# Cross-attention over selected context tokens followed by a top-2 mixture-of-experts layer

A Trainium2 kernel in raw Bass, and a series of changes to it. Each change is traced through the code, then its result is given.

The kernel loops over two batches of eight 128-row tiles: it projects normalised rows, picks context tokens by their scores, runs softmax attention in two halves per batch and adds the result to `X`. Each half is normalised again into `xn2`, stored to DRAM as `xn2_rows` and routed by an eight-expert router. The vector and tensor engines then sort 4,096 row-expert pairs into 39 blocks of 128 rows; the pool queue gathers each block's rows, the tensor engine applies the chosen expert's `W1` and `W2`, and a last loop gathers two expert rows per input row and combines them. SBUF tiles are allocated once and several are reused under other names, such as `xg = xn2` and `ya = on`, and PSUM is one tile of eight banks addressed by hand. Order between engines and DMAs comes from explicit semaphores, whose wait values are constants or computed from loop indices, and from a `pool.drain()` ahead of each indirect DMA.

## The inputs

The reference program's inputs, by name, type and shape:

~~~text
x: float32 [2, 1024, 256]
ctx_1024: float32 [2, 77, 256]
L0_xattn_Wq: float32 [256, 256]
L0_xattn_Wkv: float32 [32, 256]
L0_xattn_Wc: float32 [256, 256]
L0_ffn_w1: float32 [8, 1024, 256]
L0_ffn_w2: float32 [8, 256, 512]
L0_ffn_router_w: float32 [8, 256]
~~~

## The kernel

This version passes the check below.

~~~python
from contextlib import ExitStack
import concourse.bass as bass
from concourse import mybir
F32 = mybir.dt.float32
F32R = mybir.dt.float32r
F16 = mybir.dt.float16
BF16 = mybir.dt.bfloat16
I32 = mybir.dt.int32
U32 = mybir.dt.uint32
ALU = mybir.AluOpType
ACT = mybir.ActivationFunctionType
AX = mybir.AxisListType
ds = bass.ds
P = 128
D = 256
DC = D // P
B = 2
S = 1024
TB = S // P
T = B * TB
HT = TB // 2
NK = 77
H = 16
DH = D // H
NP = H // 2
HS = P // 2
UH = DH + 1
WG = D + NK
E = 8
FI = 512
FC = FI // P
BLK = 2 * S * B // P + E - 1
GR = 3
SCALE = 0.25
MASK = -1e30
EPS = 1e-5
assert BLK % GR == 0 and DH ** -0.5 == SCALE
HI_A, LO_A, ONE, HI_B = 0, DH, 2 * DH, 3 * DH
def build(nc, x, ctxT, Wq, WqT, WkvT, WcT, routerT, w1T, w2T, out):
    xn2_rows = nc.dram_tensor("xn2_rows", [T * P, D], F32).ap()
    y_rows = nc.dram_tensor("y_rows", [BLK * P, D], F32).ap()
    with ExitStack() as ctx:
        def sb(name, shape, dt=F32):
            return ctx.enter_context(nc.sbuf_tensor(name, shape, dt))
        def sem(name):
            return ctx.enter_context(nc.semaphore(name))
        ps = ctx.enter_context(nc.psum_tensor("ps", [P, 8, 512], F32))
        iota_f = sb("iota_f", [P, P])
        iota_p = sb("iota_p", [P, 1])
        iota_h = sb("iota_h", [P, P], F16)
        blk_h = sb("blk_h", [P, BLK], F16)
        blk_f = sb("blk_f", [P, BLK])
        tok_h = sb("tok_h", [P, T], F16)
        k128 = sb("k128", [P, T])
        desc = sb("desc", [P, NK], BF16)
        desc_e = sb("desc_e", [P, E])
        lt8 = sb("lt8", [P, E, E])
        ident = sb("ident", [P, P])
        tri = sb("tri", [P, P], BF16)
        ones = sb("ones", [P, P], BF16)
        sel_e = sb("sel_e", [P, 1])
        sel_o = sb("sel_o", [P, 1])
        neg = sb("neg", [P, H], F32R)
        half = sb("half", [P, T])
        X = sb("X", [P, T, D])
        CT = sb("CT", [P, DC, B * NK])
        WQ = sb("WQ", [P, DC, D])
        WGT = sb("WGT", [P, B, DC, WG])
        WKV = sb("WKV", [P, DC, 2 * DH])
        WC = sb("WC", [P, DC, D])
        RT = sb("RT", [P, DC, E])
        ks = sb("ks", [NK, B, 2, P])
        mvb = sb("mvb", [NK, B, DH])
        bd0 = sb("bd0", [P, B, 2 * NK])
        bd = sb("bd", [P, 2 * NK], F32R)
        vc = sb("vc", [NK, UH])
        cc = sb("cc", [NK, 1])
        bias = sb("bias", [P, NK])
        st = sb("st", [P, T, 6])
        mv = sb("mv", [P, T, 2])
        rs = sb("rs", [P, T])
        qs = sb("qs", [P, 2, H, HS])
        qT = sb("qT", [P, NP, S], F32R)
        m1 = sb("m1", [P, TB])
        m2 = sb("m2", [P, TB])
        eqw = sb("eqw", [P, TB, NK], BF16)
        oh = sb("oh", [P, TB, NK], BF16)
        mx = sb("mx", [P, 2, (HT - 1) * H + P])
        mT = sb("mT", [P, 2, 512], F32R)
        pT = sb("pT", [P, 4, 512])
        rden = sb("rden", [P, HT, H])
        on = sb("on", [P, HT, D])
        oT = sb("oT", [P, HT, DC, P])
        st2 = sb("st2", [P, HT, 6])
        mv2 = sb("mv2", [P, HT, 2])
        rs2 = sb("rs2", [P, HT])
        xn2 = sb("xn2", [P, HT, D])
        rl = sb("rl", [P, T, E])
        r1 = sb("r1", [P, T])
        r2 = sb("r2", [P, T])
        f1 = sb("f1", [P, T])
        f2 = sb("f2", [P, T])
        eq = sb("eq", [P, T, E])
        o1 = sb("o1", [P, T, E])
        o2 = sb("o2", [P, T, E])
        lm = sb("lm", [P, T, E])
        ex = sb("ex", [P, T, E])
        sme = sb("sme", [P, T])
        wt = sb("wt", [P, 2, T])
        cnt = sb("cnt", [P, T, E], BF16)
        ce = sb("ce", [P, E, T])
        nb = sb("nb", [P, E])
        cum = sb("cum", [P, E, E])
        end = sb("end", [P, E])
        base = sb("base", [P, E])
        slf = sb("slf", [P, T, E])
        pick = sb("pick", [P, T, E])
        slot = sb("slot", [P, 2, T])
        sloti = sb("sloti", [P, 2 * T], I32)
        bki = sb("bki", [P, 2 * T], I32)
        rmi = sb("rmi", [P, 2 * T], I32)
        bkh = sb("bkh", [P, 2 * T], F16)
        rmf = sb("rmf", [P, 2 * T])
        asel = sb("asel", [P, 4, P], F16)
        ebf = sb("ebf", [P, BLK])
        eb = sb("eb", [P, BLK], I32)
        idx = sb("idx", [P, BLK], U32)
        W1 = sb("W1", [P, E, DC, 2 * FI])
        W2 = sb("W2", [P, E, FC, D])
        ixs = [sb(f"ixs{j}", [P, 1], U32) for j in range(GR)]
        six = [sb(f"six{j}", [P, 1], U32) for j in range(4)]
        pT1 = pT[:].rearrange("p n q -> p (n q)")
        sc = pT1[:, 0:TB * NK].rearrange("p (t n) -> p t n", n=NK)
        nh = 2 * T * BLK // 2
        bsel = pT1[:, 0:nh].bitcast(F16).rearrange("p (t b) -> p t b", b=BLK)
        bval = pT1[:, nh:2 * nh].bitcast(F16).rearrange("p (t b) -> p t b", b=BLK)
        ebc = pT1[:, 2 * nh:2 * nh + BLK * E].rearrange("p (b e) -> p b e", e=E)
        yT = pT1[:, 0:FI].rearrange("p (c q) -> p c q", c=FC)
        xn = on
        xT = oT
        qs1 = qs[:].rearrange("p s h w -> p (s h w)")
        xg = xn2
        xgT = qs1[:, 0:D].rearrange("p (c q) -> p c q", c=DC)
        sg = qs1[:, D:D + FI]
        yb = qs1[:, D + FI:D + 2 * FI]
        ob = oT[:].rearrange("p t c q -> p t (c q)")
        ya = on
        acc = WQ
        x_in = [sem(f"x_in{i}") for i in range(B)]
        wts_in = sem("wts_in")
        expw_in = sem("expw_in")
        iotas = sem("iotas")
        consts = sem("consts")
        ln_st = sem("ln_st")
        ln_mv = sem("ln_mv")
        ln_v = sem("ln_v")
        ln_r = sem("ln_r")
        g_mm = sem("g_mm")
        g_out = sem("g_out")
        kv_mm = sem("kv_mm")
        ks_hi = sem("ks_hi")
        ks_ok = sem("ks_ok")
        ks_tr = sem("ks_tr")
        bd0_ok = sem("bd0_ok")
        xn_ok = sem("xn_ok")
        x_tr = sem("x_tr")
        xT_ok = sem("xT_ok")
        q_mm = sem("q_mm")
        q_hi = sem("q_hi")
        q_lo = sem("q_lo")
        sc_ok = sem("sc_ok")
        q_tr = sem("q_tr")
        qTa_ok = sem("qTa_ok")
        qTb_ok = sem("qTb_ok")
        am = sem("am")
        oh_ok = sem("oh_ok")
        cnt_mm = sem("cnt_mm")
        cnt_ok = sem("cnt_ok")
        bd_ok = sem("bd_ok")
        l1_mm = sem("l1_mm")
        mx_ok = sem("mx_ok")
        mx_tr = sem("mx_tr")
        mT_ok = sem("mT_ok")
        l2_mm = sem("l2_mm")
        ex_ok = sem("ex_ok")
        pv_mm = sem("pv_mm")
        rd_ok = sem("rd_ok")
        on_ok = sem("on_ok")
        o_tr = sem("o_tr")
        oT_ok = sem("oT_ok")
        wc_mm = sem("wc_mm")
        x2_ok = sem("x2_ok")
        st2_ok = sem("st2_ok")
        mv2_ok = sem("mv2_ok")
        v2_ok = sem("v2_ok")
        rs2_ok = sem("rs2_ok")
        xn2_ok = sem("xn2_ok")
        xn2_out = sem("xn2_out")
        x2_tr = sem("x2_tr")
        x2T_ok = sem("x2T_ok")
        r_mm = sem("r_mm")
        rl_ok = sem("rl_ok")
        rt = sem("rt")
        lm_ok = sem("lm_ok")
        exr_ok = sem("exr_ok")
        cnt_b = sem("cnt_b")
        pre_mm = sem("pre_mm")
        asel_ok = sem("asel_ok")
        asel_used = sem("asel_used")
        idx_ok = sem("idx_ok")
        eb_ok = sem("eb_ok")
        six_ok = sem("six_ok")
        ix_ok = sem("ix_ok")
        g_in = [sem(f"g_in{j}") for j in range(GR)]
        gx_tr = sem("gx_tr")
        gxT_ok = sem("gxT_ok")
        h_mm = sem("h_mm")
        sg_ok = sem("sg_ok")
        y_ok = sem("y_ok")
        y_tr = sem("y_tr")
        yT_ok = sem("yT_ok")
        o_mm = sem("o_mm")
        ob_ok = sem("ob_ok")
        ob_out = [sem(f"ob_out{j}") for j in range(GR)]
        y_in = [sem(f"y_in{j}") for j in range(4)]
        acc_a = sem("acc_a")
        acc_ok = sem("acc_ok")
        out_st = [sem(f"out_st{j}") for j in range(2)]
        block = ctx.enter_context(nc.Block())
        @block.sync
        def _(sp):
            sp.dma_start(X[:, 0:TB, :], x[0:S, :].rearrange("(t p) d -> p t d", p=P)).then_inc(x_in[0], 16)
            sp.dma_start(CT[:], ctxT.rearrange("(c p) n -> p c n", p=P)).then_inc(wts_in, 16)
            sp.dma_start(WQ[:], Wq.rearrange("(c p) n -> p c n", p=P)).then_inc(wts_in, 16)
            sp.dma_start(WKV[:], WkvT.rearrange("(c p) n -> p c n", p=P)).then_inc(wts_in, 16)
            for b in range(B):
                sp.dma_start(WGT[:, b, :, 0:D], WqT.rearrange("(c p) n -> p c n", p=P)).then_inc(wts_in, 16)
            sp.dma_start(WC[:], WcT.rearrange("(c p) n -> p c n", p=P)).then_inc(wts_in, 16)
            sp.dma_start(RT[:], routerT.rearrange("(c p) n -> p c n", p=P)).then_inc(wts_in, 16)
            sp.dma_start(X[:, TB:T, :], x[S:2 * S, :].rearrange("(t p) d -> p t d", p=P)).then_inc(x_in[1], 16)
            for e in range(E):
                sp.dma_start(W1[:, e], w1T[e].rearrange("(c p) n -> p c n", p=P)).then_inc(expw_in, 16)
                sp.dma_start(W2[:, e], w2T[e].rearrange("(c p) n -> p c n", p=P)).then_inc(expw_in, 16)
            with sp.Fori(0, B) as b:
                for s in range(2):
                    sp.wait_ge(xn2_ok, b * 8 + (4 * s + 4))
                    sp.dma_start(xn2_rows[ds(b * S + s * HT * P, HT * P), :].rearrange("(t p) d -> p t d", p=P),
                                 xn2[:]).then_inc(xn2_out, 16)
            with sp.Fori(0, BLK // GR) as i:
                for j in range(GR):
                    sp.wait_ge(ob_ok, i * GR + (j + 1))
                    sp.dma_start(y_rows[ds(i * (GR * P) + j * P, P), :], ob[:, j, :]).then_inc(ob_out[j], 16)
            with sp.Fori(0, T // 2) as i:
                for j in range(2):
                    sp.wait_ge(acc_ok, i * 2 + (j + 1))
                    sp.dma_start(out[ds(i * (2 * P) + j * P, P), :], acc[:, j, :]).then_inc(out_st[j], 16)
            for j in range(2):
                sp.wait_ge(out_st[j], 16 * (T // 2))
        @block.gpsimd
        def _(pool):
            def iota(t, pattern, mult=0, start=0):
                pool.iota(t, pattern=pattern, base=start, channel_multiplier=mult,
                          allow_small_or_imprecise_dtypes=True).then_inc(iotas, 1)
            iota(iota_f[:], [[1, P]])
            iota(iota_p[:], [[0, 1]], 1)
            iota(iota_h[:], [[1, P]])
            iota(blk_h[:], [[1, BLK]])
            iota(blk_f[:], [[1, BLK]])
            iota(tok_h[:], [[P, T]], 1)
            iota(k128[:], [[P, T]])
            iota(desc[:], [[-1, NK]], 0, NK)
            iota(desc_e[:], [[-1, E]], 0, E)
            iota(cum[:], [[1, E], [-1, E]])
            pool.memset(half[:], -0.5).then_inc(iotas, 1)
            pool.wait_ge(iotas, 11)
            pool.wait_ge(ln_v, 1)
            pool.tensor_tensor(rs[:], rs[:], half[:], ALU.pow).then_inc(ln_r, 1)
            with pool.Fori(0, B) as b:
                for s in range(2):
                    pool.wait_ge(v2_ok, b * 2 + (s + 1))
                    pool.tensor_tensor(rs2[:], rs2[:], half[:, 0:HT], ALU.pow).then_inc(rs2_ok, 1)
            pool.wait_ge(idx_ok, 1)
            pool.wait_ge(xn2_out, 16 * 2 * B)
            def gather(i, first):
                for j in range(GR):
                    b = i * GR + j
                    if not first:
                        pool.wait_ge(g_in[j], i * 16)
                        pool.wait_ge(gx_tr, b - (GR - 1))
                    pool.tensor_copy(ixs[j][:], idx[:, ds(b, 1)])
                    pool.drain()
                    pool.indirect_dma_start(out=xg[:, j, :], out_offset=None, in_=xn2_rows,
                                            in_offset=bass.IndirectOffsetOnAxis(ap=ixs[j][:, 0:1], axis=0)
                                            ).then_inc(g_in[j], 16)
            gather(0, True)
            with pool.Fori(1, BLK // GR) as i:
                gather(i, False)
            for j in range(GR):
                pool.wait_ge(ob_out[j], 16 * (BLK // GR))
            def collect(i, first):
                for j in range(2):
                    t = i * 2 + j
                    for k in range(2):
                        n = 2 * j + k
                        if not first:
                            pool.wait_ge(y_in[n], i * 16)
                            pool.wait_ge(acc_ok, t - 1)
                        pool.tensor_copy(six[n][:], sloti[:, ds(t + k * T, 1)].bitcast(U32))
                        pool.drain()
                        pool.indirect_dma_start(out=ya[:, n, :], out_offset=None, in_=y_rows,
                                                in_offset=bass.IndirectOffsetOnAxis(ap=six[n][:, 0:1], axis=0)
                                                ).then_inc(y_in[n], 16)
            collect(0, True)
            with pool.Fori(1, T // 2) as i:
                collect(i, False)
        @block.scalar
        def _(act):
            act.wait_ge(wts_in, 16 * 7)
            act.wait_ge(g_mm, 1)
            for b in range(B):
                act.copy(WGT[:, b, :, D:WG],
                         ps[:, 0, 0:2 * B * NK].rearrange("p (c b n) -> p c b n", c=DC, b=B)[:, :, b, :]
                         ).then_inc(g_out, 1)
            act.wait_ge(ks_tr, 1)
            act.copy(bd0[:], ps[:, 2, 0:4 * P].rearrange("p (b n) -> p b n", b=2 * B)[:, :, 0:NK]
                     .rearrange("p (b o) n -> p b o n", b=B)).then_inc(bd0_ok, 1)
            with act.Fori(0, B) as b:
                for t in range(TB + 1):
                    if t < TB:
                        act.wait_ge(x_tr, b * TB + (t + 1))
                        act.copy(xT[:, t % 2], ps[:, 0, 0:D].rearrange("p (c q) -> p c q", c=DC)).then_inc(xT_ok, 1)
                    if t >= 1:
                        u = t - 1
                        act.wait_ge(q_mm, b * TB + (u + 1))
                        act.copy(qs[:, u % 2].rearrange("p h (c w) -> p h c w", w=DH)[:, :, 0:4:3, :].bitcast(F32R),
                                 ps[:, 1 + u % 2, 0:D].rearrange("p (h w) -> p h w", w=DH).unsqueeze(2)
                                 .broadcast_to([P, H, 2, DH])).then_inc(q_hi, 1)
                    if t >= 2:
                        u = t - 2
                        act.wait_ge(q_tr, b * 2 * TB + (2 * u + 1))
                        act.copy(qT[:, 0:4, u * P:(u + 1) * P],
                                 ps[:, 3 + 2 * (u % 2), :].rearrange("p (n q) -> p n q", q=P)).then_inc(qTa_ok, 1)
                act.wait_ge(q_tr, b * 2 * TB + (2 * TB - 1))
                act.copy(qT[:, 0:4, (TB - 1) * P:TB * P],
                         ps[:, 3 + 2 * ((TB - 1) % 2), :].rearrange("p (n q) -> p n q", q=P)).then_inc(qTa_ok, 1)
                for s in range(2):
                    act.wait_ge(mx_tr, b * 2 + (s + 1))
                    act.copy(mT[:, s, :], ps[:, 7, :]).then_inc(mT_ok, 1)
                for s in range(2):
                    for h in range(H):
                        n = s * H + h
                        act.wait_ge(l2_mm, b * 2 * H + (n + 1))
                        if n >= 4:
                            act.wait_ge(pv_mm, b * 2 * H + (n - 3))
                        act.activation(pT[0:NK, n % 4, :], ps[0:NK, n % 3, :], ACT.Exp).then_inc(ex_ok, 1)
                    for g in range(2):
                        act.wait_ge(o_tr, b * 4 + (2 * s + g + 1))
                        act.copy(oT[:, 2 * g:2 * g + 2].rearrange("p t c q -> p (t c q)"), ps[:, g, :]
                                 ).then_inc(oT_ok, 1)
                    for g in range(2):
                        act.wait_ge(x2_tr, b * 4 + (2 * s + g + 1))
                        act.copy(oT[:, 2 * g:2 * g + 2].rearrange("p t c q -> p (t c q)"), ps[:, g, :]
                                 ).then_inc(x2T_ok, 1)
            act.wait_ge(lm_ok, 1)
            act.activation(ex[:], lm[:], ACT.Exp).then_inc(exr_ok, 1)
            def step(i, first):
                for j in range(GR):
                    b = i * GR + j
                    act.wait_ge(gx_tr, b + 1)
                    act.copy(xgT[:].rearrange("p c q -> p (c q)"), ps[:, 2, 0:D]).then_inc(gxT_ok, 1)
                    if not (first and j == 0):
                        store(b - 1, (j - 1) % GR, i if j else i - 1, first)
                    act.wait_ge(h_mm, b + 1)
                    act.activation(sg[:], ps[:, 0, :], ACT.Silu).then_inc(sg_ok, 1)
            def store(b, j, i, first):
                act.wait_ge(o_mm, b + 1)
                if not first:
                    act.wait_ge(ob_out[j], i * 16)
                act.copy(ob[:, j, :], ps[:, 4, 0:D]).then_inc(ob_ok, 1)
            step(0, True)
            with act.Fori(1, BLK // GR) as i:
                step(i, False)
            store(BLK - 1, GR - 1, BLK // GR - 1, False)
        @block.vector
        def _(dve):
            dve.wait_ge(iotas, 11)
            dve.tensor_scalar(ident[:], iota_f[:], iota_p[:, 0:1], None, ALU.is_equal).then_inc(consts, 1)
            dve.tensor_scalar(tri[:], iota_f[:], iota_p[:, 0:1], None, ALU.is_gt).then_inc(consts, 1)
            dve.memset(ones[:], 1.0).then_inc(consts, 1)
            dve.tensor_scalar(sel_e[:], iota_p[:], float(ONE), None, ALU.is_equal).then_inc(consts, 1)
            dve.tensor_scalar(sel_o[:], iota_p[:], float(HS + ONE), None, ALU.is_equal).then_inc(consts, 1)
            dve.tensor_scalar(neg[:], iota_f[:, 0:H], iota_p[:, 0:1], -1.0, ALU.is_equal, ALU.mult).then_inc(consts, 1)
            dve.tensor_scalar(lt8[:], cum[:], 0.0, None, ALU.is_ge).then_inc(consts, 1)
            dve.memset(ks[:], 0.0).then_inc(consts, 1)
            dve.memset(qs[:], 0.0).then_inc(consts, 1)
            dve.memset(mx[:], 0.0).then_inc(consts, 1)
            dve.wait_ge(consts, 10)
            dve.memset(qs[:, :, :, ONE:ONE + 1], 1.0).then_inc(consts, 1)
            for b in range(B):
                dve.wait_ge(x_in[b], 16)
                for t in range(TB):
                    dve.bn_stats(st[:, b * TB + t, :], X[:, b * TB + t, :]).then_inc(ln_st, 1)
            for t in range(T):
                if t % TB == 0:
                    dve.wait_ge(ln_st, T if t else TB)
                dve.bn_aggr(mv[:, t, :], st[:, t, :]).then_inc(ln_mv, 1)
            dve.wait_ge(ln_mv, T)
            dve.tensor_scalar(rs[:], mv[:, :, 1], EPS, None, ALU.add).then_inc(ln_v, 1)
            dve.wait_ge(kv_mm, 1)
            kv = ps[0:NK, 1, 0:B * 2 * DH].rearrange("p (b n) -> p b n", b=B)
            for b in range(B):
                for o in range(2):
                    for at in (HI_A, LO_A):
                        dve.tensor_scalar(ks[:, b, o, o * HS + at:o * HS + at + DH].bitcast(F32R),
                                          kv[:, b, 0:DH], SCALE, None, ALU.mult).then_inc(ks_hi, 1)
            dve.tensor_copy(mvb[:], kv[:, :, DH:2 * DH]).then_inc(ks_ok, 1)
            dve.wait_ge(ks_hi, 4 * B)
            for b in range(B):
                for o in range(2):
                    dve.scalar_tensor_tensor(ks[:, b, o, o * HS + HI_B:o * HS + HI_B + DH], kv[:, b, 0:DH], SCALE,
                                             ks[:, b, o, o * HS:o * HS + DH], ALU.mult, ALU.subtract
                                             ).then_inc(ks_ok, 1)
            dve.wait_ge(ln_r, 1)
            dve.wait_ge(bd0_ok, 1)
            dve.wait_ge(consts, 11)
            with dve.Fori(0, B) as b:
                for t in range(TB + 2):
                    if t < TB:
                        if t >= 2:
                            dve.wait_ge(x_tr, b * TB + (t - 1))
                        dve.tensor_scalar(xn[:, t % 2, :], X[:, ds(b * TB + t, 1), :].rearrange("p a d -> p (a d)"),
                                          mv[:, ds(b * TB + t, 1), 0], rs[:, ds(b * TB + t, 1)],
                                          ALU.subtract, ALU.mult).then_inc(xn_ok, 1)
                    if 1 <= t <= TB:
                        u = t - 1
                        dve.wait_ge(q_hi, b * TB + (u + 1))
                        qv = qs[:, u % 2]
                        dve.tensor_tensor(qv[:, :, LO_A:LO_A + DH],
                                          ps[:, 1 + u % 2, 0:D].rearrange("p (h w) -> p h w", w=DH),
                                          qv[:, :, HI_A:HI_A + DH], ALU.subtract).then_inc(q_lo, 1)
                        dve.tensor_copy(sc[:, u, :], ps[:, 1 + u % 2, D:WG]).then_inc(sc_ok, 1)
                    if t >= 2:
                        u = t - 2
                        dve.wait_ge(q_tr, b * 2 * TB + (2 * u + 2))
                        dve.tensor_copy(qT[:, 4:8, u * P:(u + 1) * P],
                                        ps[:, 4 + 2 * (u % 2), :].rearrange("p (n q) -> p n q", q=P)
                                        ).then_inc(qTb_ok, 1)
                dve.wait_ge(sc_ok, b * TB + TB)
                dve.tensor_reduce(m1[:], sc[:], AX.X, ALU.max).then_inc(am, 1)
                dve.wait_ge(am, b * 4 + 1)
                dve.tensor_tensor(eqw[:], sc[:], m1[:].unsqueeze(2).broadcast_to([P, TB, NK]), ALU.is_equal
                                  ).then_inc(am, 1)
                dve.wait_ge(am, b * 4 + 2)
                dve.tensor_tensor(eqw[:], eqw[:], desc[:].unsqueeze(1).broadcast_to([P, TB, NK]), ALU.mult
                                  ).then_inc(am, 1)
                dve.wait_ge(am, b * 4 + 3)
                dve.tensor_reduce(m2[:], eqw[:], AX.X, ALU.max).then_inc(am, 1)
                dve.wait_ge(am, b * 4 + 4)
                dve.tensor_tensor(oh[:], eqw[:], m2[:].unsqueeze(2).broadcast_to([P, TB, NK]), ALU.is_equal
                                  ).then_inc(oh_ok, 1)
                dve.wait_ge(cnt_mm, b + 1)
                dve.tensor_scalar(bias[:], ps[:, 0, 0:NK], 0.5, MASK, ALU.is_lt, ALU.mult).then_inc(cnt_ok, 1)
                dve.tensor_copy(cc[:], ps[0:NK, 7, 0:1]).then_inc(cnt_ok, 1)
                dve.wait_ge(cnt_ok, b * 2 + 2)
                for o, sel in enumerate((sel_e, sel_o)):
                    dve.scalar_tensor_tensor(bd[:, o * NK:(o + 1) * NK], bias[:], sel[:, 0:1],
                                             bd0[:, ds(b, 1), o * NK:(o + 1) * NK].rearrange("p a n -> p (a n)"),
                                             ALU.mult, ALU.add).then_inc(bd_ok, 1)
                dve.tensor_scalar(vc[:, 0:DH], mvb[:, ds(b, 1), :].rearrange("p a n -> p (a n)"), cc[:, 0:1], None,
                                  ALU.mult).then_inc(bd_ok, 1)
                dve.tensor_copy(vc[:, DH:UH], cc[:]).then_inc(bd_ok, 1)
                for u in range(2 * TB):
                    t, g = divmod(u, 2)
                    k = 1 + 2 * (u % 3)
                    dve.wait_ge(l1_mm, b * 2 * TB + (u + 1))
                    dve.tensor_reduce(mx[:, t // HT, (t % HT) * H + g * 8:(t % HT) * H + g * 8 + 8],
                                      ps[:, k:k + 2, 0:4 * NK].rearrange("p k (h n) -> p k h n", n=NK),
                                      AX.X, ALU.max).then_inc(mx_ok, 1)
                for s in range(2):
                    dve.wait_ge(pv_mm, b * 2 * H + (s + 1) * H)
                    for i in range(HT):
                        dve.reciprocal(rden[:, i, :], ps[:, 3 + i, 0:H * UH].rearrange("p (h w) -> p h w", w=UH)[:, :, DH]
                                       ).then_inc(rd_ok, 1)
                    for i in range(HT):
                        dve.wait_ge(rd_ok, b * 8 + (4 * s + i + 1))
                        dve.tensor_tensor(on[:, i, :].rearrange("p (h w) -> p h w", w=DH),
                                          ps[:, 3 + i, 0:H * UH].rearrange("p (h w) -> p h w", w=UH)[:, :, 0:DH],
                                          rden[:, i, :].unsqueeze(2).broadcast_to([P, H, DH]), ALU.mult
                                          ).then_inc(on_ok, 1)
                    for g in range(2):
                        dve.wait_ge(wc_mm, b * 4 + (2 * s + g + 1))
                        xv = X[:, ds(b * TB + (4 * s + 2 * g), 2), :]
                        dve.tensor_tensor(xv, xv, ps[:, (2, 7)[g], :].rearrange("p (t d) -> p t d", d=D), ALU.add
                                          ).then_inc(x2_ok, 1)
                    dve.wait_ge(ln_r, 1)
                    dve.wait_ge(x2_ok, b * 4 + (2 * s + 2))
                    for i in range(HT):
                        dve.bn_stats(st2[:, i, :], X[:, ds(b * TB + (4 * s + i), 1), :].rearrange("p a d -> p (a d)")
                                     ).then_inc(st2_ok, 1)
                    for i in range(HT):
                        dve.wait_ge(ln_r, 1)
                        dve.wait_ge(st2_ok, b * 8 + (4 * s + i + 1))
                        dve.bn_aggr(mv2[:, i, :], st2[:, i, :]).then_inc(mv2_ok, 1)
                    dve.wait_ge(mv2_ok, b * 8 + (4 * s + 4))
                    dve.tensor_scalar(rs2[:], mv2[:, :, 1], EPS, None, ALU.add).then_inc(v2_ok, 1)
                    dve.wait_ge(rs2_ok, b * 2 + (s + 1))
                    dve.wait_ge(xn2_out, b * 32 + 16 * s)
                    for i in range(HT):
                        dve.tensor_scalar(xn2[:, i, :], X[:, ds(b * TB + (4 * s + i), 1), :].rearrange("p a d -> p (a d)"),
                                          mv2[:, i, 0:1], rs2[:, i:i + 1], ALU.subtract, ALU.mult).then_inc(xn2_ok, 1)
                    dve.wait_ge(r_mm, b * 2 + (s + 1))
                    dve.tensor_copy(rl[:, ds(b * TB + 4 * s, HT), :], ps[:, 2, 0:HT * E].rearrange("p (t e) -> p t e", e=E)
                                    ).then_inc(rl_ok, 1)
            links = [0]
            def link(ins):
                links[0] += 1
                ins.then_inc(rt, 1)
                dve.wait_ge(rt, links[0])
            def wide(a):
                return a.unsqueeze(2).broadcast_to([P, T, E])
            dve.wait_ge(rl_ok, 2 * B)
            dese = desc_e[:].unsqueeze(1).broadcast_to([P, T, E])
            link(dve.tensor_reduce(r1[:], rl[:], AX.X, ALU.max))
            dve.tensor_tensor(lm[:], rl[:], wide(r1[:]), ALU.subtract).then_inc(lm_ok, 1)
            link(dve.tensor_tensor(eq[:], rl[:], wide(r1[:]), ALU.is_equal))
            link(dve.tensor_tensor(eq[:], eq[:], dese, ALU.mult))
            link(dve.tensor_reduce(f1[:], eq[:], AX.X, ALU.max))
            link(dve.tensor_tensor(o1[:], eq[:], wide(f1[:]), ALU.is_equal))
            link(dve.scalar_tensor_tensor(rl[:], o1[:], -1e38, rl[:], ALU.mult, ALU.add))
            link(dve.tensor_reduce(r2[:], rl[:], AX.X, ALU.max))
            link(dve.tensor_tensor(eq[:], rl[:], wide(r2[:]), ALU.is_equal))
            link(dve.tensor_tensor(eq[:], eq[:], dese, ALU.mult))
            link(dve.tensor_reduce(f2[:], eq[:], AX.X, ALU.max))
            link(dve.tensor_tensor(o2[:], eq[:], wide(f2[:]), ALU.is_equal))
            dve.tensor_tensor(cnt[:], o1[:], o2[:], ALU.add).then_inc(cnt_b, 1)
            dve.wait_ge(exr_ok, 1)
            link(dve.tensor_reduce(sme[:], ex[:], AX.X, ALU.add))
            link(dve.reciprocal(wt[:, 0, :], sme[:]))
            link(dve.tensor_tensor(ex[:], ex[:], o2[:], ALU.mult))
            link(dve.tensor_reduce(sme[:], ex[:], AX.X, ALU.add))
            link(dve.tensor_tensor(wt[:, 1, :], sme[:], wt[:, 0, :], ALU.mult))
            dve.wait_ge(pre_mm, 1)
            link(dve.tensor_tensor(ce[:], ps[:, 1, 0:E].unsqueeze(2).broadcast_to([P, E, T]),
                                   k128[:].unsqueeze(1).broadcast_to([P, E, T]), ALU.is_gt))
            link(dve.tensor_reduce(nb[:], ce[:], AX.X, ALU.add))
            link(dve.tensor_tensor(cum[:], lt8[:], nb[:].unsqueeze(1).broadcast_to([P, E, E]), ALU.mult))
            link(dve.tensor_reduce(end[:], cum[:], AX.X, ALU.add))
            link(dve.tensor_tensor(base[:], end[:], nb[:], ALU.subtract))
            link(dve.tensor_scalar(base[:], base[:], float(P), None, ALU.mult))
            link(dve.tensor_tensor(slf[:], ps[:, 0, 0:T * E].rearrange("p (t e) -> p t e", e=E),
                                   base[:].unsqueeze(1).broadcast_to([P, T, E]), ALU.add))
            for k, o in enumerate((o1, o2)):
                link(dve.tensor_tensor(pick[:], slf[:], o[:], ALU.mult))
                link(dve.tensor_reduce(slot[:, k, :], pick[:], AX.X, ALU.add))
            link(dve.tensor_copy(sloti[:], slot[:].rearrange("p k t -> p (k t)")))
            link(dve.tensor_scalar(bki[:], sloti[:], 7, None, ALU.logical_shift_right))
            link(dve.tensor_scalar(rmi[:], sloti[:], P - 1, None, ALU.bitwise_and))
            link(dve.tensor_copy(bkh[:], bki[:]))
            link(dve.tensor_copy(rmf[:], rmi[:]))
            link(dve.tensor_tensor(bsel[:], blk_h[:].unsqueeze(1).broadcast_to([P, 2 * T, BLK]),
                                   bkh[:].unsqueeze(2).broadcast_to([P, 2 * T, BLK]), ALU.is_equal))
            for k in range(2):
                link(dve.tensor_tensor(bval[:, k * T:(k + 1) * T, :], bsel[:, k * T:(k + 1) * T, :],
                                       tok_h[:].unsqueeze(2).broadcast_to([P, T, BLK]), ALU.mult))
            def spread(i, first):
                for j in range(4):
                    if not first:
                        dve.wait_ge(asel_used, i * 4 + (j - 3))
                    dve.tensor_scalar(asel[:, j, :], iota_h[:], rmf[:, ds(i * 4 + j, 1)], None, ALU.is_equal
                                      ).then_inc(asel_ok, 1)
            spread(0, True)
            with dve.Fori(1, 2 * T // 4) as i:
                spread(i, False)
            link(dve.tensor_tensor(ebc[:], blk_f[:].unsqueeze(2).broadcast_to([P, BLK, E]),
                                   end[:].unsqueeze(1).broadcast_to([P, BLK, E]), ALU.is_ge))
            link(dve.tensor_reduce(ebf[:], ebc[:], AX.X, ALU.add))
            dve.tensor_scalar(eb[:], ebf[:], float(E - 1), None, ALU.min).then_inc(eb_ok, 1)
            dve.wait_ge(asel_used, 2 * T)
            dve.tensor_copy(idx[:], ps[:, 2, 0:BLK]).then_inc(idx_ok, 1)
            def step(i):
                for j in range(GR):
                    b = i * GR + j
                    dve.wait_ge(sg_ok, b + 1)
                    dve.tensor_tensor(yb[:], sg[:], ps[:, 1, :], ALU.mult).then_inc(y_ok, 1)
                    dve.wait_ge(y_tr, b + 1)
                    dve.tensor_copy(yT[:].rearrange("p c q -> p (c q)"), ps[:, 3, :]).then_inc(yT_ok, 1)
            with dve.Fori(0, BLK // GR) as i:
                step(i)
            def combine(i, first):
                for j in range(2):
                    t = i * 2 + j
                    if not first:
                        dve.wait_ge(out_st[j], i * 16)
                    dve.wait_ge(y_in[2 * j], i * 16 + 16)
                    dve.scalar_tensor_tensor(acc[:, j, :], ya[:, 2 * j, :], wt[:, 0, ds(t, 1)],
                                             X[:, ds(t, 1), :].rearrange("p a d -> p (a d)"), ALU.mult, ALU.add
                                             ).then_inc(acc_a, 1)
                    dve.wait_ge(y_in[2 * j + 1], i * 16 + 16)
                    dve.wait_ge(acc_a, t + 1)
                    dve.scalar_tensor_tensor(acc[:, j, :], ya[:, 2 * j + 1, :], wt[:, 1, ds(t, 1)], acc[:, j, :],
                                             ALU.mult, ALU.add).then_inc(acc_ok, 1)
            combine(0, True)
            with dve.Fori(1, T // 2) as i:
                combine(i, False)
        @block.tensor
        def _(pe):
            pe.wait_ge(wts_in, 16 * 7)
            for c in range(DC):
                for k in range(DC):
                    mm = pe.matmul(ps[:, 0, c * B * NK:(c + 1) * B * NK], WQ[:, k, c * P:(c + 1) * P], CT[:, k, :],
                                   start=(k == 0), stop=(k == DC - 1))
            mm.then_inc(g_mm, 1)
            for b in range(B):
                for k in range(DC):
                    mm = pe.matmul(ps[0:NK, 1, b * 2 * DH:(b + 1) * 2 * DH], CT[:, k, b * NK:(b + 1) * NK], WKV[:, k, :],
                                   start=(k == 0), stop=(k == DC - 1))
            mm.then_inc(kv_mm, 1)
            pe.wait_ge(consts, 11)
            pe.wait_ge(ks_ok, 2 * B + 1)
            for n in range(2 * B):
                mm = pe.transpose(ps[:, 2, n * P:n * P + NK], ks[:, n // 2, n % 2, :], ident[0:NK, 0:NK])
            mm.then_inc(ks_tr, 1)
            pe.wait_ge(g_out, B)
            pe.wait_ge(bd0_ok, 1)
            with pe.Fori(0, B) as b:
                def turn_x(t):
                    pe.wait_ge(xn_ok, b * TB + (t + 1))
                    for c in range(DC):
                        mm = pe.transpose(ps[:, 0, c * P:(c + 1) * P], xn[:, t % 2, c * P:(c + 1) * P], ident[:])
                    mm.then_inc(x_tr, 1)
                def project(t):
                    pe.wait_ge(xT_ok, b * TB + (t + 1))
                    if t >= 2:
                        pe.wait_ge(sc_ok, b * TB + (t - 1))
                    for c in range(DC):
                        mm = pe.matmul(ps[:, 1 + t % 2, 0:WG], xT[:, t % 2, c, :],
                                       WGT[:, ds(b, 1), c, :].rearrange("p a n -> p (a n)"),
                                       start=(c == 0), stop=(c == DC - 1))
                    mm.then_inc(q_mm, 1)
                def turn_q(t):
                    pe.wait_ge(q_lo, b * TB + (t + 1))
                    if t >= 2:
                        pe.wait_ge(qTa_ok, b * TB + (t - 1))
                        pe.wait_ge(qTb_ok, b * TB + (t - 1))
                    for g in range(2):
                        for n in range(4):
                            a = 2 * (4 * g + n)
                            mm = pe.transpose(ps[:, 3 + 2 * (t % 2) + g, n * P:(n + 1) * P],
                                              qs[:, t % 2, a:a + 2, :].rearrange("p h w -> p (h w)"), ident[:])
                        mm.then_inc(q_tr, 1)
                pe.wait_ge(rl_ok, b * 2)
                turn_x(0)
                for t in range(TB):
                    project(t)
                    if t + 1 < TB:
                        turn_x(t + 1)
                    turn_q(t)
                pe.wait_ge(oh_ok, b + 1)
                for t in range(TB):
                    pe.matmul(ps[:, 0, 0:NK], ones[:], oh[:, t, :], start=(t == 0), stop=(t == TB - 1))
                for t in range(TB):
                    mm = pe.matmul(ps[0:NK, 7, 0:1], oh[:, t, :], ones[:, 0:1], start=(t == 0), stop=(t == TB - 1))
                mm.then_inc(cnt_mm, 1)
                pe.wait_ge(bd_ok, b * 4 + 4)
                pe.wait_ge(qTa_ok, b * TB + TB)
                pe.wait_ge(qTb_ok, b * TB + TB)
                for u in range(2 * TB):
                    t, g = divmod(u, 2)
                    k = 1 + 2 * (u % 3)
                    if u >= 3:
                        pe.wait_ge(mx_ok, b * 2 * TB + (u - 2))
                    for n in range(4):
                        mm = pe.matmul(ps[:, k + n // 2, (n % 2) * 2 * NK:(n % 2 + 1) * 2 * NK],
                                       qT[:, 4 * g + n, t * P:(t + 1) * P], bd[:], start=True, stop=True)
                    mm.then_inc(l1_mm, 1)
                for s in range(2):
                    pe.wait_ge(mx_ok, b * 2 * TB + (TB * (s + 1)))
                    if s == 1:
                        pe.wait_ge(mT_ok, b * 2 + 1)
                    for i in range(HT):
                        mm = pe.transpose(ps[:, 7, i * P:(i + 1) * P], mx[:, s, i * H:i * H + P], ident[:])
                    mm.then_inc(mx_tr, 1)
                pe.wait_ge(mx_ok, b * 2 * TB + 2 * TB)
                def logits(n):
                    s, h = divmod(n, H)
                    if n >= 3:
                        pe.wait_ge(ex_ok, b * 2 * H + (n - 2))
                    pe.matmul(ps[0:NK, n % 3, :], bd[:, (h % 2) * NK:(h % 2 + 1) * NK],
                              qT[:, h // 2, s * 512:(s + 1) * 512], start=True, stop=False)
                    pe.matmul(ps[0:NK, n % 3, :], neg[:, h:h + 1].broadcast_to([P, NK]), mT[:, s, :], start=False, stop=True
                              ).then_inc(l2_mm, 1)
                def sums(n):
                    s, h = divmod(n, H)
                    pe.wait_ge(ex_ok, b * 2 * H + (n + 1))
                    for i in range(HT):
                        mm = pe.matmul(ps[:, 3 + i, h * UH:(h + 1) * UH], pT[0:NK, n % 4, i * P:(i + 1) * P], vc[:],
                                       start=True, stop=True)
                    mm.then_inc(pv_mm, 1)
                for s in range(2):
                    pe.wait_ge(mT_ok, b * 2 + (s + 1))
                    for h in range(2):
                        logits(s * H + h)
                    for h in range(H):
                        if h + 2 < H:
                            logits(s * H + h + 2)
                        sums(s * H + h)
                    for g in range(2):
                        for i in range(2 * g, 2 * g + 2):
                            pe.wait_ge(on_ok, b * 8 + (4 * s + i + 1))
                            for c in range(DC):
                                mm = pe.transpose(ps[:, g, ((i % 2) * DC + c) * P:((i % 2) * DC + c + 1) * P],
                                                  on[:, i, c * P:(c + 1) * P], ident[:])
                        mm.then_inc(o_tr, 1)
                    for g in range(2):
                        pe.wait_ge(oT_ok, b * 4 + (2 * s + g + 1))
                        for i in range(2 * g, 2 * g + 2):
                            for c in range(DC):
                                mm = pe.matmul(ps[:, (2, 7)[g], (i % 2) * D:(i % 2 + 1) * D], oT[:, i, c, :], WC[:, c, :],
                                               start=(c == 0), stop=(c == DC - 1))
                        mm.then_inc(wc_mm, 1)
                    for g in range(2):
                        for i in range(2 * g, 2 * g + 2):
                            pe.wait_ge(xn2_ok, b * 8 + (4 * s + i + 1))
                            for c in range(DC):
                                mm = pe.transpose(ps[:, g, ((i % 2) * DC + c) * P:((i % 2) * DC + c + 1) * P],
                                                  xn2[:, i, c * P:(c + 1) * P], ident[:])
                        mm.then_inc(x2_tr, 1)
                    for g in range(2):
                        pe.wait_ge(x2T_ok, b * 4 + (2 * s + g + 1))
                        for i in range(2 * g, 2 * g + 2):
                            for c in range(DC):
                                mm = pe.matmul(ps[:, 2, i * E:(i + 1) * E], oT[:, i, c, :], RT[:, c, :],
                                               start=(c == 0), stop=(c == DC - 1))
                    mm.then_inc(r_mm, 1)
                    pe.wait_ge(rl_ok, b * 2 + (s + 1))
            pe.wait_ge(cnt_b, 1)
            pe.matmul(ps[:, 0, 0:T * E], tri[:], cnt[:].rearrange("p t e -> p (t e)"), start=True, stop=False)
            for t in range(T - 1):
                pe.matmul(ps[:, 0, (t + 1) * E:T * E].rearrange("p (t e) -> p t e", e=E), ones[:],
                          cnt[:, t, :].unsqueeze(1).broadcast_to([P, T - 1 - t, E]), start=False, stop=(t == T - 2))
            for t in range(T):
                mm = pe.matmul(ps[:, 1, 0:E], ones[:], cnt[:, t, :], start=(t == 0), stop=(t == T - 1))
            mm.then_inc(pre_mm, 1)
            for n in range(2 * T):
                pe.wait_ge(asel_ok, n + 1)
                pe.matmul(ps[:, 2, 0:BLK], asel[:, n % 4, :], bval[:, n, :], start=(n == 0), stop=(n == 2 * T - 1)
                          ).then_inc(asel_used, 1)
            pe.wait_ge(expw_in, 16 * 2 * E)
            pe.wait_ge(eb_ok, 1)
            pe.wait_ge(idx_ok, 1)
            def turn_rows(j, value):
                pe.wait_ge(g_in[j], value)
                for c in range(DC):
                    mm = pe.transpose(ps[:, 2, c * P:(c + 1) * P], xg[:, j, c * P:(c + 1) * P], ident[:])
                mm.then_inc(gx_tr, 1)
            def inner(b, e):
                pe.wait_ge(gxT_ok, b + 1)
                for f in range(2):
                    for c in range(DC):
                        mm = pe.matmul(ps[:, f, :], xgT[:, c, :],
                                       W1[:, ds(e, 1), c, f * FI:(f + 1) * FI].rearrange("p a n -> p (a n)"),
                                       start=(c == 0), stop=(c == DC - 1))
                mm.then_inc(h_mm, 1)
            def outer(b, e):
                pe.wait_ge(yT_ok, b + 1)
                for c in range(FC):
                    mm = pe.matmul(ps[:, 4, 0:D], yT[:, c, :], W2[:, ds(e, 1), c, :].rearrange("p a n -> p (a n)"),
                                   start=(c == 0), stop=(c == FC - 1))
                mm.then_inc(o_mm, 1)
            def turn_y(b):
                pe.wait_ge(y_ok, b + 1)
                for c in range(FC):
                    mm = pe.transpose(ps[:, 3, c * P:(c + 1) * P], yb[:, c * P:(c + 1) * P], ident[:])
                mm.then_inc(y_tr, 1)
            def expert(b):
                return pe.value_load(eb[0:1, ds(b, 1)], min_val=0, max_val=E - 1)
            def step(i, first, last):
                for j in range(GR):
                    b = i * GR + j
                    inner(b, expert(b))
                    if not (last and j == GR - 1):
                        turn_rows((j + 1) % GR, i * 16 + (16 if j < GR - 1 else 32))
                    if not (first and j == 0):
                        e = expert(b - 1)
                        if not (first and j == 1):
                            pe.wait_ge(ob_ok, b - 1)
                        outer(b - 1, e)
                    turn_y(b)
            turn_rows(0, 16)
            step(0, True, False)
            with pe.Fori(1, BLK // GR - 1) as i:
                step(i, False, False)
            step(BLK // GR - 1, False, True)
            e = expert(BLK - 1)
            pe.wait_ge(ob_ok, BLK - 1)
            outer(BLK - 1, e)
def kernel(x, ctx_1024, L0_xattn_Wq, L0_xattn_Wkv, L0_xattn_Wc, L0_ffn_w1, L0_ffn_w2, L0_ffn_router_w):
    import numpy as np
    from concourse import bacc
    from concourse.bass_utils import run_bass_kernel_spmd
    nc = bacc.Bacc("TRN2", target_bir_lowering=False, num_devices=1)
    laid = {
        "x": np.asarray(x).reshape(B * S, D),
        "ctxT": np.asarray(ctx_1024).reshape(B * NK, D).T,
        "Wq": np.asarray(L0_xattn_Wq),
        "WqT": np.asarray(L0_xattn_Wq).T,
        "WkvT": np.asarray(L0_xattn_Wkv).T,
        "WcT": np.asarray(L0_xattn_Wc).T,
        "routerT": np.asarray(L0_ffn_router_w).T,
        "w1T": np.asarray(L0_ffn_w1).transpose(0, 2, 1),
        "w2T": np.asarray(L0_ffn_w2).transpose(0, 2, 1),
    }
    arrays, args = {}, {}
    for name, a in laid.items():
        arrays[f"in_{name}"] = np.ascontiguousarray(a)
        args[name] = nc.dram_tensor(f"in_{name}", a.shape, mybir.dt.from_np(a.dtype), kind="ExternalInput").ap()
    args["out"] = nc.dram_tensor("out_x", [B * S, D], F32, kind="ExternalOutput").ap()
    build(nc, **args)
    r = run_bass_kernel_spmd(nc, [arrays], core_ids=[0])
    return r.results[0]["out_x"].reshape(B, S, D)
~~~

## The check

Each version is built for the chip and then run in the instruction-level simulator with its race detector on. The run must end, and the outputs must be finite and agree with the reference within bounds. A version can fail by a data race (a PSUM bank conflict among them), a semaphore race, a deadlock, NaN or inf, wrong values, a read of memory that it has not written, or a refusal by the build. The simulator fills memory that was never written with NaN and refuses most reads of bytes that still belong to an earlier tile.

## Change 1, to the kernel above

~~~diff
--- before.py
+++ after.py
@@ -60,7 +60,7 @@
         ones = sb("ones", [P, P], BF16)
         sel_e = sb("sel_e", [P, 1])
         sel_o = sb("sel_o", [P, 1])
-        neg = sb("neg", [P, H], F32R)
+        neg = sb("neg", [P, H, NK], F32R)
         half = sb("half", [P, T])
         X = sb("X", [P, T, D])
         CT = sb("CT", [P, DC, B * NK])
@@ -79,8 +79,11 @@
         st = sb("st", [P, T, 6])
         mv = sb("mv", [P, T, 2])
         rs = sb("rs", [P, T])
+        xn = sb("xn", [P, 2, D])
+        xT = sb("xT", [P, 2, DC, P])
         qs = sb("qs", [P, 2, H, HS])
         qT = sb("qT", [P, NP, S], F32R)
+        sc = sb("sc", [P, TB, NK])
         m1 = sb("m1", [P, TB])
         m2 = sb("m2", [P, TB])
         eqw = sb("eqw", [P, TB, NK], BF16)
@@ -287,8 +290,8 @@
                     if not first:
                         pool.wait_ge(g_in[j], i * 16)
                         pool.wait_ge(gx_tr, b - (GR - 1))
-                    pool.tensor_copy(ixs[j][:], idx[:, ds(b, 1)])
-                    pool.drain()
+                    pool.tensor_copy(ixs[j][:], idx[:, ds(b, 1)]).then_inc(ix_ok, 1)
+                    pool.wait_ge(ix_ok, b + 1)
                     pool.indirect_dma_start(out=xg[:, j, :], out_offset=None, in_=xn2_rows,
                                             in_offset=bass.IndirectOffsetOnAxis(ap=ixs[j][:, 0:1], axis=0)
                                             ).then_inc(g_in[j], 16)
@@ -305,8 +308,8 @@
                         if not first:
                             pool.wait_ge(y_in[n], i * 16)
                             pool.wait_ge(acc_ok, t - 1)
-                        pool.tensor_copy(six[n][:], sloti[:, ds(t + k * T, 1)].bitcast(U32))
-                        pool.drain()
+                        pool.tensor_copy(six[n][:], sloti[:, ds(t + k * T, 1)].bitcast(U32)).then_inc(six_ok, 1)
+                        pool.wait_ge(six_ok, i * 4 + (n + 1))
                         pool.indirect_dma_start(out=ya[:, n, :], out_offset=None, in_=y_rows,
                                                 in_offset=bass.IndirectOffsetOnAxis(ap=six[n][:, 0:1], axis=0)
                                                 ).then_inc(y_in[n], 16)
@@ -369,7 +372,7 @@
                     act.wait_ge(gx_tr, b + 1)
                     act.copy(xgT[:].rearrange("p c q -> p (c q)"), ps[:, 2, 0:D]).then_inc(gxT_ok, 1)
                     if not (first and j == 0):
-                        store(b - 1, (j - 1) % GR, i if j else i - 1, first)
+                        store(b - 1, (j - 1) % GR, i if j else i - 1, first or (j == 0 and False))
                     act.wait_ge(h_mm, b + 1)
                     act.activation(sg[:], ps[:, 0, :], ACT.Silu).then_inc(sg_ok, 1)
             def store(b, j, i, first):
@@ -492,13 +495,11 @@
                         xv = X[:, ds(b * TB + (4 * s + 2 * g), 2), :]
                         dve.tensor_tensor(xv, xv, ps[:, (2, 7)[g], :].rearrange("p (t d) -> p t d", d=D), ALU.add
                                           ).then_inc(x2_ok, 1)
-                    dve.wait_ge(ln_r, 1)
                     dve.wait_ge(x2_ok, b * 4 + (2 * s + 2))
                     for i in range(HT):
                         dve.bn_stats(st2[:, i, :], X[:, ds(b * TB + (4 * s + i), 1), :].rearrange("p a d -> p (a d)")
                                      ).then_inc(st2_ok, 1)
                     for i in range(HT):
-                        dve.wait_ge(ln_r, 1)
                         dve.wait_ge(st2_ok, b * 8 + (4 * s + i + 1))
                         dve.bn_aggr(mv2[:, i, :], st2[:, i, :]).then_inc(mv2_ok, 1)
                     dve.wait_ge(mv2_ok, b * 8 + (4 * s + 4))
@@ -781,19 +782,20 @@
                     if not (last and j == GR - 1):
                         turn_rows((j + 1) % GR, i * 16 + (16 if j < GR - 1 else 32))
                     if not (first and j == 0):
-                        e = expert(b - 1)
-                        if not (first and j == 1):
+                        if j == 0 or not first:
+                            if not (first and j <= 1):
+                                pe.wait_ge(ob_ok, b - 1)
+                        elif j == 2:
                             pe.wait_ge(ob_ok, b - 1)
-                        outer(b - 1, e)
+                        outer(b - 1, expert(b - 1))
                     turn_y(b)
             turn_rows(0, 16)
             step(0, True, False)
             with pe.Fori(1, BLK // GR - 1) as i:
                 step(i, False, False)
             step(BLK // GR - 1, False, True)
-            e = expert(BLK - 1)
             pe.wait_ge(ob_ok, BLK - 1)
-            outer(BLK - 1, e)
+            outer(BLK - 1, expert(BLK - 1))
 def kernel(x, ctx_1024, L0_xattn_Wq, L0_xattn_Wkv, L0_xattn_Wc, L0_ffn_w1, L0_ffn_w2, L0_ffn_router_w):
     import numpy as np
     from concourse import bacc
~~~

The change enlarges `neg` to `[P, H, NK]`, declares separate `xn`, `xT` and `sc` buffers, replaces pool drains with `ix_ok` and `six_ok` waits, drops two `ln_r` waits and reorders expert loads. Two things are to be checked: whether the added tiles fit in SBUF beside the existing ones, and whether the write of `neg` and its read in `logits` agree with its new shape.

Every `sb(...)` tile is entered on one `ExitStack`, so all are live together. In bytes per partition, the kernel's tiles from `iota_f` to `W1` take 178,312. The diff adds 4,864 for `neg` (4,928 in place of 64), 2,048 for `xn`, 2,048 for `xT` and 2,464 for `sc`, together 11,424. The names are then rebound by `xn = on`, `xT = oT` and the `sc = pT1[:, 0:TB * NK]` line, so the three new tiles are never used but keep their space.

The tiles ahead of `W2` now take 189,736. The Trainium skill, page "SBUF — State Buffer", gives about 208 KiB usable, which leaves about 23,000. `W2 = sb("W2", [P, E, FC, D])` needs 8 × 4 × 256 × 4 = 32,768, so it cannot be placed.

The write of `neg[:]`, now 16 × 77 per partition, still takes `iota_f[:, 0:H]` of 16, and `logits` broadcasts a rank-three slice to `[P, NK]`. These shapes disagree too, but both lines run after all allocations, so `W2` stops the build first.

Verdict: the build refuses it.

Result: the version was refused by the build.

~~~text
AssertionError: ran out of SBUF while allocating tensor W2 (dt.float32[128, 8, 4, 256]); need 32768B, have 22784B (base=206560, top=229344)
  line 820, in kernel: build(nc, **args)
  line 132, in build: W2 = sb("W2", [P, E, FC, D])
  line 44, in sb: return ctx.enter_context(nc.sbuf_tensor(name, shape, dt))
~~~

## Change 2, to the kernel above

~~~diff
--- before.py
+++ after.py
@@ -287,8 +287,8 @@
                     if not first:
                         pool.wait_ge(g_in[j], i * 16)
                         pool.wait_ge(gx_tr, b - (GR - 1))
-                    pool.tensor_copy(ixs[j][:], idx[:, ds(b, 1)])
-                    pool.drain()
+                    pool.tensor_copy(ixs[j][:], idx[:, ds(b, 1)]).then_inc(ix_ok, 1)
+                    pool.wait_ge(ix_ok, b + 1)
                     pool.indirect_dma_start(out=xg[:, j, :], out_offset=None, in_=xn2_rows,
                                             in_offset=bass.IndirectOffsetOnAxis(ap=ixs[j][:, 0:1], axis=0)
                                             ).then_inc(g_in[j], 16)
@@ -305,8 +305,8 @@
                         if not first:
                             pool.wait_ge(y_in[n], i * 16)
                             pool.wait_ge(acc_ok, t - 1)
-                        pool.tensor_copy(six[n][:], sloti[:, ds(t + k * T, 1)].bitcast(U32))
-                        pool.drain()
+                        pool.tensor_copy(six[n][:], sloti[:, ds(t + k * T, 1)].bitcast(U32)).then_inc(six_ok, 1)
+                        pool.wait_ge(six_ok, i * 4 + (n + 1))
                         pool.indirect_dma_start(out=ya[:, n, :], out_offset=None, in_=y_rows,
                                                 in_offset=bass.IndirectOffsetOnAxis(ap=six[n][:, 0:1], axis=0)
                                                 ).then_inc(y_in[n], 16)
@@ -369,7 +369,7 @@
                     act.wait_ge(gx_tr, b + 1)
                     act.copy(xgT[:].rearrange("p c q -> p (c q)"), ps[:, 2, 0:D]).then_inc(gxT_ok, 1)
                     if not (first and j == 0):
-                        store(b - 1, (j - 1) % GR, i if j else i - 1, first)
+                        store(b - 1, (j - 1) % GR, i if j else i - 1, first or (j == 0 and False))
                     act.wait_ge(h_mm, b + 1)
                     act.activation(sg[:], ps[:, 0, :], ACT.Silu).then_inc(sg_ok, 1)
             def store(b, j, i, first):
@@ -492,13 +492,11 @@
                         xv = X[:, ds(b * TB + (4 * s + 2 * g), 2), :]
                         dve.tensor_tensor(xv, xv, ps[:, (2, 7)[g], :].rearrange("p (t d) -> p t d", d=D), ALU.add
                                           ).then_inc(x2_ok, 1)
-                    dve.wait_ge(ln_r, 1)
                     dve.wait_ge(x2_ok, b * 4 + (2 * s + 2))
                     for i in range(HT):
                         dve.bn_stats(st2[:, i, :], X[:, ds(b * TB + (4 * s + i), 1), :].rearrange("p a d -> p (a d)")
                                      ).then_inc(st2_ok, 1)
                     for i in range(HT):
-                        dve.wait_ge(ln_r, 1)
                         dve.wait_ge(st2_ok, b * 8 + (4 * s + i + 1))
                         dve.bn_aggr(mv2[:, i, :], st2[:, i, :]).then_inc(mv2_ok, 1)
                     dve.wait_ge(mv2_ok, b * 8 + (4 * s + 4))
@@ -648,7 +646,6 @@
                             mm = pe.transpose(ps[:, 3 + 2 * (t % 2) + g, n * P:(n + 1) * P],
                                               qs[:, t % 2, a:a + 2, :].rearrange("p h w -> p (h w)"), ident[:])
                         mm.then_inc(q_tr, 1)
-                pe.wait_ge(rl_ok, b * 2)
                 turn_x(0)
                 for t in range(TB):
                     project(t)
@@ -781,19 +778,20 @@
                     if not (last and j == GR - 1):
                         turn_rows((j + 1) % GR, i * 16 + (16 if j < GR - 1 else 32))
                     if not (first and j == 0):
-                        e = expert(b - 1)
-                        if not (first and j == 1):
+                        if j == 0 or not first:
+                            if not (first and j <= 1):
+                                pe.wait_ge(ob_ok, b - 1)
+                        elif j == 2:
                             pe.wait_ge(ob_ok, b - 1)
-                        outer(b - 1, e)
+                        outer(b - 1, expert(b - 1))
                     turn_y(b)
             turn_rows(0, 16)
             step(0, True, False)
             with pe.Fori(1, BLK // GR - 1) as i:
                 step(i, False, False)
             step(BLK // GR - 1, False, True)
-            e = expert(BLK - 1)
             pe.wait_ge(ob_ok, BLK - 1)
-            outer(BLK - 1, e)
+            outer(BLK - 1, expert(BLK - 1))
 def kernel(x, ctx_1024, L0_xattn_Wq, L0_xattn_Wkv, L0_xattn_Wc, L0_ffn_w1, L0_ffn_w2, L0_ffn_router_w):
     import numpy as np
     from concourse import bacc
~~~

The change replaces the pool drains with `ix_ok` and `six_ok` waits, drops two `ln_r` waits and the `rl_ok` wait before `turn_x(0)`, and rearranges expert loads and `ob_ok` waits. Two things are to be checked: whether each index copy has landed before its indirect DMA reads it, and whether the remaining waits order `turn_x` and `project` after the previous batch's reads of their PSUM banks.

The copy into `ixs[j]` adds 1 to `ix_ok`, once for each `b` from 0 to 38, and `pool.wait_ge(ix_ok, b + 1)` stands before the indirect DMA. In `collect`, `n = 2 * j + k` runs 0 to 3 per trip, so `i * 4 + (n + 1)` counts the 32 copies exactly. The Trainium skill, page "GPSIMD Engine Reference", states that completion means all eight cores are done and the writes are in SBUF. Each index column has therefore landed when its DMA is issued.

`turn_x(0)` writes bank 0; `project` writes banks 1 and 2. The previous batch's last readers of banks 0 and 1 are the scalar copies that raise `x2T_ok`, awaited before the router matmuls. Bank 2 is last read by the copy into `rl`, and the half with `s == 1` ends on `pe.wait_ge(rl_ok, b * 2 + (s + 1))`, 2 for batch 0, which equals the removed count.

`ln_r` is raised once and awaited before the batch loop. The new branches skip `ob_ok` only at `b == 1`, the first `outer`.

Verdict: it passes the check.

Result: the version passed the check.

## Change 3, to the kernel above

~~~diff
--- before.py
+++ after.py
@@ -504,7 +504,6 @@
                     dve.wait_ge(mv2_ok, b * 8 + (4 * s + 4))
                     dve.tensor_scalar(rs2[:], mv2[:, :, 1], EPS, None, ALU.add).then_inc(v2_ok, 1)
                     dve.wait_ge(rs2_ok, b * 2 + (s + 1))
-                    dve.wait_ge(xn2_out, b * 32 + 16 * s)
                     for i in range(HT):
                         dve.tensor_scalar(xn2[:, i, :], X[:, ds(b * TB + (4 * s + i), 1), :].rearrange("p a d -> p (a d)"),
                                           mv2[:, i, 0:1], rs2[:, i:i + 1], ALU.subtract, ALU.mult).then_inc(xn2_ok, 1)
~~~

The change removes the vector engine's `xn2_out` wait ahead of the normalisation that writes `xn2`. Two things are to be checked: whether the tensor engine's transposes of the previous half have finished reading `xn2` before it is rewritten, and whether the sync queue's store of that half to `xn2_rows` has finished reading `xn2` by then.

The tensor engine reads `xn2` in the transposes that raise `x2_tr`. The scalar engine's copies follow them and raise `x2T_ok`, and the router matmuls wait for those before raising `r_mm`. The vector engine closes each half with `dve.wait_ge(r_mm, b * 2 + (s + 1))` and the copy into `rl`. When it starts the next half, the transposes' reads of `xn2` are over.

The other reader is the sync queue's DMA from `xn2[:]` to `xn2_rows`. It is issued once `xn2_ok` reaches 4 for the first half, moves 512 KiB, and reports its end only by adding 16 to `xn2_out`. The only remaining wait on that semaphore is `pool.wait_ge(xn2_out, 16 * 2 * B)`, which lies behind the pool's whole `rs2_ok` loop.

At `b` = 0, `s` = 1 the vector engine waits for `pv_mm`, `wc_mm`, `ln_r`, `rs2_ok` and its own counts, none of which follows from the store. It can then write `xn2[:, 0, :]` while the DMA of half 0 is still reading it, so rows of the wrong half may reach `xn2_rows`. This is a data race on `xn2`.

Verdict: it fails with a data race.

Result: the version failed with a data race.

~~~text
RaceCondition: Single-core race (core 0)
WRITE(xn2) without proper synchronization with prior op READ(xn2) that updates xn2_out to 16, but this WRITE only waited on xn2_out >= 0. The prior op is SDMA packets on HWDGE queue of SP (qSPDynamicHW) engines 0,1,2,3,4,5,6,7,8,9,10,11,12,13,14,15 (#25 on engine 0).
Prior Instruction I-93 :  SP DMACopy out=[dt.float32@xn2_rows_set:R[SP_tmp_91][[256, 128], [32768, 4], [1, 256]], R64[SP_bcreg1_lo:SP_bcreg1_hi]] in=[dt.float32@xn2_set:[[1024, 128], [256, 4], [1, 256]], R64[SP_bcreg1_lo:SP_bcreg1_hi]] queue=qSPDynamicHW mode=Copy oob_is_err=True cce_op=AluOpType.bypass single_packet=False ant_dge_precooked=True  update:S[xn2_out]+=16
[cut]
~~~
